# A change to a kernel

A Trainium2 kernel in Tile. Each change is traced through the code before it is run; then its result is given, and at the end why.

## The kernel

This version passes the check below.

~~~python
from collections import deque
from contextlib import ExitStack
import concourse.bass as bass
import concourse.tile as tile
from concourse import mybir
from concourse.masks import make_identity
from concourse._compat import with_exitstack
F32 = mybir.dt.float32
AF = mybir.ActivationFunctionType
ALU = mybir.AluOpType
AX = mybir.AxisListType
PSUM = bass.MemoryType.PSUM
@with_exitstack
def kernel_body(
    ctx: ExitStack,
    tc: tile.TileContext,
    x: bass.AP,
    w1t: bass.AP,
    b1: bass.AP,
    a1: bass.AP,
    w2t: bass.AP,
    b2: bass.AP,
    a2: bass.AP,
    wat: bass.AP,
    ba: bass.AP,
    aa: bass.AP,
    m0: bass.AP,
    m1: bass.AP,
    m2: bass.AP,
    m3: bass.AP,
    c0: bass.AP,
    c1: bass.AP,
    c2: bass.AP,
    c3: bass.AP,
    f0: bass.AP,
    f1: bass.AP,
    f2: bass.AP,
    out: bass.AP,
):
    nc = tc.nc
    B, C, H, W = x.shape
    N = H * W
    CR = w1t.shape[1]
    F = 512
    NB = N // F
    NC = NB // 2
    R = C // 3
    STEPS = 16
    IMG = NB * STEPS
    LEAD = STEPS + 6
    last = B * IMG
    xv = x.rearrange("b (r g) y z -> b r g (y z)", g=3)
    ov = out.rearrange("b (r g) y z -> b r g (y z)", g=3)
    const = ctx.enter_context(tc.tile_pool(name="const", bufs=1))
    xpool = ctx.enter_context(tc.tile_pool(name="xpool", bufs=3))
    xin = ctx.enter_context(tc.tile_pool(name="xin", bufs=2))
    vpool = ctx.enter_context(tc.tile_pool(name="vpool", bufs=NC + 2))
    fold = ctx.enter_context(tc.tile_pool(name="fold", bufs=1))
    kpool = ctx.enter_context(tc.tile_pool(name="kpool", bufs=2))
    work = ctx.enter_context(tc.tile_pool(name="work", bufs=1))
    small = ctx.enter_context(tc.tile_pool(name="small", bufs=2))
    dens = ctx.enter_context(tc.tile_pool(name="dens", bufs=1))
    ps_sc = ctx.enter_context(tc.tile_pool(name="ps_sc", bufs=1, space=PSUM))
    ps_mx = ctx.enter_context(tc.tile_pool(name="ps_mx", bufs=1, space=PSUM))
    ps_b = ctx.enter_context(tc.tile_pool(name="ps_b", bufs=1, space=PSUM))
    turns = []
    for i in range(2):
        turn = ps_b.tile([128, 2, F], F32, tag=f"b{i}", name=f"b{i}")
        turns.append(turn)
    ctx.enter_context(tc.manual_schedule())
    def load(t, b, c):
        for s in range(2):
            at = s * N // 2 + c * F
            nc.sync.dma_start(out=t[R * s : R * s + R], in_=xv[b, :, :, at : at + F])
    xi = {}
    free = {"xi": 2, "xc": 3}
    def visit(b, c, what):
        free["xi"] -= 1
        t = xin.tile([128, 3, F], F32, tag="xi", name=f"xi_{what}_{b}_{c}")
        load(t, b, c)
        xi[what, b, c] = t
    def leave(b, c, what):
        free["xi"] += 1
        xi.pop((what, b, c))
    visit(0, 0, "st")
    visit(0, 1, "st")
    ident = const.tile([128, 128], F32, name="ident")
    make_identity(nc, ident)
    gavg = const.tile([128, 128], F32, name="gavg")
    gq = gavg.rearrange("p (s a b) -> p s a b", s=2, b=2)
    idq = ident.rearrange("p (s a b) -> p s a b", s=2, b=2)
    gs = const.tile([128, R // 2], F32, name="gs")
    nc.vector.tensor_tensor(gs, idq[:, 0, :, 0], idq[:, 0, :, 1], ALU.add)
    nc.vector.tensor_tensor(gs, gs, idq[:, 1, :, 0], ALU.add)
    nc.vector.tensor_tensor(gs, gs, idq[:, 1, :, 1], ALU.add)
    nc.vector.tensor_scalar(gs, gs, 0.25, None, ALU.mult)
    for s in range(2):
        for i in range(2):
            nc.vector.tensor_copy(gq[:, s, :, i], gs)
    slope = const.tile([128, 3], F32, name="slope")
    for i, a in enumerate((a1, a2, aa)):
        nc.scalar.dma_start(out=slope[:, i : i + 1], in_=a.partition_broadcast(128))
    nslope = const.tile([128, 3], F32, name="nslope")
    nc.vector.tensor_scalar(nslope, slope, -1.0, None, ALU.mult)
    w1r = const.tile([128, 3, 128], F32, name="w1r")
    w2r = const.tile([128, 3, 128], F32, name="w2r")
    wa_sb = const.tile([128, 3, C], F32, name="wa_sb")
    bq = const.tile([128, 2], F32, name="bq")
    bk = const.tile([128, 2], F32, name="bk")
    ba_row = const.tile([128, C], F32, name="ba_row")
    one_row = const.tile([128, 128], F32, name="one_row")
    for t in (w1r, w2r, bq, ba_row, one_row):
        nc.vector.memset(t, 0.0)
    nc.vector.memset(one_row[0:1], 1.0)
    nc.vector.memset(one_row[R : R + 1], 1.0)
    nc.vector.tensor_reduce(out=bk[:, 0:1], in_=ident[:, CR::32], axis=AX.X, op=ALU.add)
    for k in range(4):
        nc.scalar.dma_start(out=bq[32 * k : 32 * k + CR, 0:1], in_=b1.unsqueeze(1))
        nc.scalar.dma_start(out=bk[32 * k : 32 * k + CR, 0:1], in_=b2.unsqueeze(1))
    for t in (bq, bk):
        nc.vector.tensor_scalar(t[:, 1:2], t[:, 0:1], -1.0, None, ALU.mult)
    bufs = []
    for i in range(17):
        buf = dens.tile([128, 2 * F], F32, tag=f"d{i}", name=f"d{i}")
        bufs.append(buf)
    st = bufs[0]
    s1 = st[:, 0 : 3 * CR].rearrange("p (g o) -> p g o", g=3)
    s2 = st[:, 3 * CR : 6 * CR].rearrange("p (g o) -> p g o", g=3)
    sa = st[:, 6 * CR : 6 * CR + 3 * C].rearrange("p (g o) -> p g o", g=3)
    sb = st[:, 6 * CR + 3 * C : 6 * CR + 4 * C]
    for s in range(2):
        p = slice(R * s, R * s + R)
        nc.scalar.dma_start(out=s1[p], in_=w1t.rearrange("(r g) o -> r g o", g=3))
        nc.scalar.dma_start(out=s2[p], in_=w2t.rearrange("(r g) o -> r g o", g=3))
        nc.scalar.dma_start(out=sa[p], in_=wat.rearrange("(r g) o -> r g o", g=3))
        nc.scalar.dma_start(out=sb[R * s : R * s + 1], in_=ba.unsqueeze(0))
    for k in range(4):
        at = slice(32 * k, 32 * k + CR)
        nc.vector.tensor_copy(w1r[:, :, at], s1)
        p = slice(R * (k % 2), R * (k % 2) + R)
        nc.vector.tensor_copy(w2r[p, :, at], s2[p])
    for g in range(3):
        nc.vector.tensor_copy(
            wa_sb[:, g, :].rearrange("p (h r) -> p h r", h=3),
            sa[:, g, :].rearrange("p (r h) -> p h r", h=3),
        )
    for s in range(2):
        p = slice(R * s, R * s + 1)
        nc.vector.tensor_copy(
            ba_row[p].rearrange("p (h r) -> p h r", h=3),
            sb[p].rearrange("p (r h) -> p h r", h=3),
        )
    negmax = const.tile([128, 4, 128], F32, name="negmax")
    nc.gpsimd.memset(negmax, 0.0)
    mm = const.tile([128, 3, 24], F32, name="mm")
    cb = const.tile([128, 3, 10], F32, name="cb")
    ff = const.tile([128, 3, 9], F32, name="ff")
    for src, dst, at, n in (
        (m0, mm, 0, 3), (m1, mm, 3, 9), (m2, mm, 12, 9), (m3, mm, 21, 3),
        (c0, cb, 0, 3), (c1, cb, 3, 3), (c2, cb, 6, 3), (c3, cb, 9, 1),
        (f0, ff, 0, 3), (f1, ff, 3, 3), (f2, ff, 6, 3),
    ):
        for s in range(2):
            nc.scalar.dma_start(
                out=dst[R * s : R * s + R, :, at : at + n],
                in_=src.rearrange("(r g) i j -> r g (i j)", g=3),
            )
    wsp = const.tile([128, 3, 24], F32, name="wsp")
    tf = const.tile([128, 3, 9], F32, name="tf")
    la = const.tile([128, 3, 3], F32, name="la")
    lb = const.tile([128, 3, 3], F32, name="lb")
    lc = const.tile([128, 3, 9], F32, name="lc")
    sp = bufs[1][:, 0:432].rearrange("p (a g n) -> p a g n", a=6, g=3)
    e = sp[:, 0]
    nc.vector.scalar_tensor_tensor(e, mm, -1.0, mm, ALU.mult, ALU.max)
    nc.scalar.activation(e, e, AF.Exp, scale=-1.0)
    d = sp[:, 1]
    nc.vector.tensor_scalar(d, e, 2.0, None, ALU.add)
    nc.vector.reciprocal(d, d)
    s = sp[:, 2]
    nc.vector.tensor_tensor(s, e, d, ALU.mult)
    z = sp[:, 3]
    nc.vector.tensor_tensor(z, s, s, ALU.mult)
    p = sp[:, 4]
    nc.vector.tensor_scalar(p, z, 1.0 / 15.0, None, ALU.mult)
    for k in (13.0, 11.0, 9.0, 7.0, 5.0, 3.0):
        nc.vector.scalar_tensor_tensor(p, p, 1.0 / k, z, ALU.add, ALU.mult)
    nc.vector.scalar_tensor_tensor(p, p, 1.0, s, ALU.add, ALU.mult)
    nc.vector.tensor_scalar(d, mm, 0.0, None, ALU.max)
    nc.vector.scalar_tensor_tensor(wsp, p, 2.0, d, ALU.mult, ALU.add)
    nc.scalar.activation(tf, ff, AF.Tanh)
    q = sp[:, 5, :, 0:3]
    nc.vector.tensor_copy(lb, cb[:, :, 3:6])
    for j in range(3):
        w1j = wsp[:, :, 3 + j : 12 : 3]
        nc.vector.tensor_tensor(
            lc[:, :, j::3], w1j, tf[:, :, j : j + 1].to_broadcast([128, 3, 3]), ALU.mult
        )
        nc.vector.tensor_tensor(
            q, w1j, cb[:, :, j : j + 1].to_broadcast([128, 3, 3]), ALU.mult
        )
        nc.vector.tensor_tensor(lb, lb, q, ALU.add)
        dst = q if j else la
        nc.vector.tensor_tensor(
            dst, w1j, wsp[:, :, j : j + 1].to_broadcast([128, 3, 3]), ALU.mult
        )
        if j:
            nc.vector.tensor_tensor(la, la, q, ALU.add)
    wx = const.tile([128, 3, 2, 3], F32, name="wx")
    bx = const.tile([128, 2, 3, 2, 3], F32, name="bx")
    nc.vector.tensor_copy(wx[:, :, 0, :], wsp[:, :, 0:3])
    nc.vector.tensor_copy(wx[:, :, 1, :], la)
    for i, k in enumerate((-0.5, 0.5)):
        nc.vector.scalar_tensor_tensor(
            bx[:, i, :, 0, :], wsp[:, :, 0:3], k, cb[:, :, 0:3], ALU.mult, ALU.add
        )
        nc.vector.scalar_tensor_tensor(bx[:, i, :, 1, :], la, k, lb, ALU.mult, ALU.add)
    due = {}
    now = [0]
    def at(t, fn, cost=0.0, act=0.0):
        due.setdefault(max(t, now[0]), []).append((fn, cost, act))
    credit = {"DVE": 0.0, "ACT": 0.0}
    units = deque()
    jobs = deque()
    guest = [0]
    stream = [False]
    loads = deque()
    def job(parts, first=False):
        hold = max(k for k, _, _, _, reads in parts if reads)
        (jobs.appendleft if first else jobs.append)((hold, parts))
    def misc():
        return turns[(now[0] // STEPS + 1) % 2]
    def request(kind, fn):
        loads.append((kind, fn))
    def run_due(t):
        todo = due.get(t, [])
        i = 0
        while i < len(todo):
            fn, cost, act = todo[i]
            fn()
            credit["DVE"] -= cost
            credit["ACT"] -= act
            i += 1
        due.pop(t, None)
    def work_off(t, rate):
        now[0] = t
        run_due(t)
        while jobs and guest[0] <= t:
            hold, parts = jobs[0]
            p = t % STEPS
            if stream[0] and (p < 3 or p + hold > STEPS - 2):
                break
            jobs.popleft()
            guest[0] = t + hold
            for k, fn, cost, act, _ in parts:
                at(t + k, fn, cost, act)
            run_due(t)
        held = set()
        for kind, fn in list(loads):
            if free[kind] > 0 and kind not in held:
                loads.remove((kind, fn))
                fn()
            else:
                held.add(kind)
        density_step(t, rate)
    stats = {}
    norms = {}
    def norm_stat(key, k, src):
        if key not in stats:
            stats[key] = small.tile(
                [128, 24, 6], F32, tag="st", bufs=3, name=f"st_{key[0]}_{key[1]}"
            )
        nc.vector.bn_stats(stats[key][:, k, :], src)
    def norm_end(key, n, t, then=None):
        nm = f"{key[0]}_{key[1]}"
        cell = {}
        def first():
            mv = cell["mv"] = small.tile([128, 2], F32, tag="mv", name=f"mv_{nm}")
            nc.vector.bn_aggr(mv, stats.pop(key)[:, 0:n, :])
        def mean():
            pm = cell["pm"] = misc()
            nc.tensor.matmul(pm[:, 0, 0:2], lhsT=gavg, rhs=cell["mv"], start=True, stop=True)
        def second():
            mv, pm = cell["mv"], cell["pm"]
            res = cell["res"] = small.tile([128, 2], F32, tag="nrm", bufs=4, name=f"nrm_{nm}")
            nc.vector.tensor_copy(res, pm[:, 0, 0:2])
            dv = cell["dv"] = small.tile([128, 2], F32, tag="dv", name=f"dv_{nm}")
            nc.vector.tensor_tensor(dv[:, 0:1], mv[:, 0:1], res[:, 0:1], ALU.subtract)
            nc.vector.tensor_tensor(dv[:, 0:1], dv[:, 0:1], dv[:, 0:1], ALU.mult)
            nc.vector.tensor_copy(dv[:, 1:2], dv[:, 0:1])
        def variance():
            pm = cell["pm"]
            nc.tensor.matmul(pm[:, 1, 0:2], lhsT=gavg, rhs=cell["dv"], start=True, stop=True)
        def third():
            res, pm = cell["res"], cell["pm"]
            ve = cell["ve"] = small.tile([128, 1], F32, tag="ve", name=f"ve_{nm}")
            nc.vector.tensor_tensor(ve, res[:, 1:2], pm[:, 1, 0:1], ALU.add)
            nc.vector.tensor_scalar(ve, ve, 1e-5, None, ALU.add)
            at(now[0] + 1, root, 0.0, 2.8)
            at(now[0] + 2, fourth, 1.5)
        def root():
            sq = cell["sq"] = small.tile([128, 1], F32, tag="sq", name=f"sq_{nm}")
            nc.scalar.activation(sq, cell["ve"], AF.Sqrt)
        def fourth():
            res, ve, sq = cell["res"], cell["ve"], cell["sq"]
            rq = small.tile([128, 1], F32, tag="rq", name=f"rq_{nm}")
            nc.vector.reciprocal(rq, sq)
            nc.vector.tensor_tensor(rq, rq, ve, ALU.mult)
            nc.vector.tensor_tensor(rq, rq, sq, ALU.add)
            nc.vector.tensor_scalar(rq, rq, 0.5, None, ALU.mult)
            nc.vector.reciprocal(res[:, 1:2], rq)
            norms[key] = res
            if key[1] == 1:
                nmr = small.tile([128, 1], F32, tag="nmr", name=f"nmr_{nm}")
                nc.vector.scalar_tensor_tensor(
                    nmr, res[:, 0:1], -1.0, res[:, 1:2], ALU.mult, ALU.mult
                )
                wn = small.tile([128, 3, 2, 3], F32, tag="wn", name=f"wn_{nm}")
                nc.vector.tensor_scalar(wn, wx, res[:, 1:2], None, ALU.mult)
                bn = small.tile([128, 2, 3, 2, 3], F32, tag="bn", name=f"bn_{nm}")
                for i in range(2):
                    nc.vector.scalar_tensor_tensor(
                        bn[:, i].rearrange("p a b c -> p (a b c)"),
                        wx.rearrange("p a b c -> p (a b c)"), nmr,
                        bx[:, i].rearrange("p a b c -> p (a b c)"), ALU.mult, ALU.add,
                    )
                norms[key] = wn, bn
            if then:
                then()
        def begin():
            job([
                (0, mean, 0.0, 0.0, True), (1, second, 0.8, 0.0, True),
                (2, variance, 0.0, 0.0, True), (3, third, 0.4, 0.0, True),
            ])
        at(t, first, 0.4)
        at(t + 1, begin)
    wf = {}
    def weights(b, then):
        res = norms[b, 0]
        cell = {}
        def scale():
            for k, src, n in (("q", w1r, 2), ("k", w2r, 1), ("v", wa_sb, 1)):
                d = wf[k, b] = fold.tile(
                    [128, 3, src.shape[2]], F32, tag=f"w{k}", bufs=n, name=f"w{k}_{b}"
                )
                nc.scalar.activation(d, src, AF.Copy, scale=res[:, 1:2])
            mb = cell["mb"] = fold.tile([128, 128], F32, tag="mb", name=f"mb_{b}")
            nc.vector.tensor_copy(mb, res[:, 0:1].to_broadcast([128, 128]))
        def products():
            pf = cell["pf"] = misc()
            p = slice(0, R)
            for g in range(3):
                nc.tensor.matmul(
                    pf[:, 0, 0:2], lhsT=wf["q", b][p, g, :], rhs=res[p, 0:2],
                    start=g == 0, stop=g == 2,
                )
            for g in range(3):
                nc.tensor.matmul(
                    pf[:, 0, 2:4], lhsT=wf["k", b][:, g, :], rhs=res[:, 0:2],
                    start=g == 0, stop=g == 2,
                )
            for g in range(3):
                nc.tensor.matmul(
                    pf[:, 1, 0:C], lhsT=cell["mb"][p], rhs=wf["v", b][p, g, :],
                    start=g == 0, stop=g == 2,
                )
        def offsets():
            pf = cell["pf"]
            for k, src, at_, n in (("bq", bq, 0, 2), ("bk", bk, 2, 1)):
                d = wf[k, b] = fold.tile([128, 2], F32, tag=k, bufs=n, name=f"{k}_{b}")
                nc.vector.tensor_tensor(
                    d[:, 0:1], src[:, 0:1], pf[:, 0, at_ : at_ + 1], ALU.subtract
                )
                nc.vector.tensor_scalar(d[:, 1:2], d[:, 0:1], -1.0, None, ALU.mult)
            d = wf["ba", b] = fold.tile([128, C], F32, tag="ba", name=f"ba_{b}")
            nc.vector.tensor_tensor(d, ba_row, pf[:, 1, 0:C], ALU.subtract)
            then()
        at(now[0] + 1, scale, 0.3, 2.0)
        at(now[0] + 3, lambda: job([
            (0, products, 0.0, 0.0, True), (1, offsets, 1.0, 0.0, True),
        ]))
    kt = {}
    vt = {}
    qt = {}
    def prelu(dst, src, nm, bias, nslope):
        n = 1
        for k in src.shape[1:]:
            n *= k
        parts = []
        def first():
            for i in range(2):
                u = work.tile([128, 768], F32, tag=f"pr{i}", name=f"pr{i}_{nm}")
                parts.append(u)
            for u, sign, k in zip(parts, (1.0, -1.0), (0, 1)):
                u = u[bias[1], 0:n] if bias else u[:, 0:n]
                if len(src.shape) == 3:
                    u = u.rearrange("p (a n) -> p a n", a=src.shape[1])
                if bias:
                    nc.scalar.activation(
                        u, src, AF.Relu, bias=bias[0][bias[1], k : k + 1], scale=sign
                    )
                else:
                    nc.scalar.activation(u, src, AF.Relu, scale=sign)
        def last():
            for i, d in enumerate(dst):
                m = n // len(dst)
                a, c_ = (
                    u[bias[1] if bias else slice(0, 128), m * i : m * i + m] for u in parts
                )
                if len(d.shape) == 3:
                    a, c_ = (u.rearrange("p (a n) -> p a n", a=d.shape[1]) for u in (a, c_))
                nc.vector.scalar_tensor_tensor(d, c_, nslope, a, ALU.mult, ALU.add)
        return first, last
    def keys(b, c, what, done=None):
        t = xi[what, b, c]
        cell = {}
        def begin():
            if b not in kt:
                kt[b] = kpool.tile([128, N // 4], F32, tag="k", name=f"k_{b}")
            pk = misc()
            for g in range(3):
                nc.tensor.matmul(
                    pk[:, 0, :], lhsT=wf["k", b][:, g, :], rhs=t[:, g, :], start=g == 0, stop=g == 2
                )
            p = slice(64 * (c % 2), 64 * (c % 2) + 64)
            u = (c // 2) * F
            cell["first"], cell["last"] = prelu(
                [kt[b][p, u : u + F]], pk[p, 0, :], f"k_{b}_{c}", (wf["bk", b], p), nslope[p, 1:2]
            )
            if done:
                done()
        job([
            (0, begin, 0.0, 0.0, True), (1, lambda: cell["first"](), 0.0, 1.4, True),
            (2, lambda: cell["last"](), 0.75, 0.0, False),
        ])
    def queries(b, c, what, done=None):
        t = xi[what, b, c]
        every = slice(0, 128)
        cell = {}
        def begin():
            q = qt[b, c] = work.tile([128, 2, F], F32, tag="q", bufs=2, name=f"q_{b}_{c}")
            pq = cell["pq"] = misc()
            for g in range(3):
                for s in range(2):
                    p = slice(R * s, R * s + R)
                    nc.tensor.matmul(
                        pq[:, s, :], lhsT=wf["q", b][p, g, :], rhs=t[p, g, :],
                        start=g == 0, stop=g == 2,
                    )
            for s in range(2):
                half(s)
            if done:
                done()
        def half(s):
            cell[s] = prelu(
                [qt[b, c][:, s, :]], cell["pq"][:, s, :], f"q_{b}_{c}_{s}", (wf["bq", b], every),
                nslope[:, 0:1],
            )
        job([
            (0, begin, 0.0, 0.0, True),
            (1, lambda: cell[0][0](), 0.0, 1.4, True), (2, lambda: cell[0][1](), 0.75, 0.0, False),
            (2, lambda: cell[1][0](), 0.0, 1.4, True), (3, lambda: cell[1][1](), 0.75, 0.0, False),
        ])
    def values(b, c, i, what, done=None):
        t = xi[what, b, c]
        cell = {}
        def begin():
            if (b, c) not in vt:
                v = vt[b, c] = vpool.tile([128, 2, 4, C + 1], F32, tag="v", name=f"v_{b}_{c}")
                nc.gpsimd.memset(v[:, :, :, C : C + 1], 1.0)
            v = vt[b, c]
            pv = misc()
            for j in range(2):
                k = 2 * i + j
                for g in range(4):
                    for s in range(2):
                        p = slice(R * s, R * s + R)
                        nc.tensor.matmul(
                            pv[:, s, j * C : j * C + C],
                            lhsT=t[p, g, k * 128 : k * 128 + 128] if g < 3 else one_row[p],
                            rhs=wf["v", b][p, g, :] if g < 3 else wf["ba", b][p],
                            start=g == 0, stop=g == 3,
                        )
            cell["first"], cell["last"] = prelu(
                [v[:, s, 2 * i : 2 * i + 2, 0:C] for s in range(2)],
                pv[:, :, 0 : 2 * C], f"v_{b}_{c}_{i}", None, nslope[:, 2:3],
            )
            if done:
                done()
        job([
            (0, begin, 0.0, 0.0, True), (1, lambda: cell["first"](), 0.0, 1.62, True),
            (2, lambda: cell["last"](), 1.2, 0.0, False),
        ])
    rowmax = {}
    def tile_of(q, n, j):
        a = (n % 2) * 256 + (j % 2) * 128
        return q[:, j // 2, a : a + 128]
    def max_step(m):
        b, n, i = m // IMG, m % IMG // STEPS, m % STEPS
        if b >= B:
            return
        if i == 0:
            rowmax[b, n] = small.tile([128, 4, 4], F32, tag="rm", bufs=3, name=f"rm_{b}_{n}")
        j, k = divmod(i, 4)
        sc = ps_mx.tile([128, 2, F], F32, tag="mx", name=f"mx_{b}_{n}_{i}")
        for s in range(2):
            g = 2 * (k % 2) + s
            r = slice(32 * g, 32 * g + CR)
            u = (k // 2) * F
            nc.tensor.matmul(
                sc[:, s, :], lhsT=tile_of(qt[b, n // 2], n, j)[r], rhs=kt[b][r, u : u + F],
                start=True, stop=True,
            )
        nc.vector.tensor_reduce(
            out=rowmax[b, n][:, j, k : k + 1], in_=sc, axis=AX.XY, op=ALU.max
        )
        if i == STEPS - 1:
            max_end(b, n)
    def max_end(b, n):
        rm = small.tile([128, 4], F32, tag="rn", name=f"rn_{b}_{n}")
        nm = negmax
        cell = {}
        def collect():
            nc.vector.tensor_reduce(
                out=rm, in_=rowmax.pop((b, n)), axis=AX.X, op=ALU.max, negate=True
            )
            nc.vector.tensor_copy(nm[:, :, CR::32], rm.unsqueeze(2).to_broadcast([128, 4, 4]))
        def turn():
            pt = cell["pt"] = misc()
            for t in range(4):
                nc.tensor.transpose(pt[:, 0, t * 128 : (t + 1) * 128], nm[:, t, :], ident)
        def add():
            u = (n % 2) * 256
            q = qt[b, n // 2][:, :, u : u + 256]
            nc.vector.tensor_tensor(
                q, q, cell["pt"][:, 0, :].rearrange("p (s t) -> p s t", s=2), ALU.add
            )
        def begin():
            job([(0, turn, 0.0, 0.0, True), (1, add, 0.7, 0.0, True)], first=True)
        at(now[0], collect, 0.4)
        at(now[0] + 1, begin)
    ex = {}
    acc = {}
    xc = {}
    loaded = {}
    def scores(t):
        b, n, p = t // IMG, t % IMG // STEPS, t % STEPS
        sc = ps_sc.tile([128, 2, F], F32, tag="sc", name=f"sc_{b}_{n}_{p}")
        e = ex[t] = work.tile([128, 2, F], F32, tag="e", bufs=2, name=f"e_{b}_{n}_{p}")
        u = (n % 2) * 256
        for s in range(2):
            g = 2 * (p % 2) + s
            r = slice(32 * g, 32 * g + CR + 1)
            k = (p // 2) * 128
            nc.tensor.matmul(
                sc[:, s, :], lhsT=kt[b][r, k : k + 128], rhs=qt[b, n // 2][r, :, u : u + 256],
                start=True, stop=True,
            )
        return lambda: nc.scalar.activation(e, sc, AF.Exp)
    def attend(t):
        b, n, p = t // IMG, t % IMG // STEPS, t % STEPS
        if p == 0:
            acc[b, n] = turns[(b * NB + n) % 2].rearrange("p a (j c) -> p (a j) c", j=2)
        a, e = acc[b, n], ex.pop(t)
        v = vt[b, 2 * (p // 8) + p % 2]
        for s in range(2):
            for j in range(4):
                nc.tensor.matmul(
                    a[:, j, 0 : C + 1], lhsT=e[:, s, j * 128 : j * 128 + 128],
                    rhs=v[:, s, p // 2 % 4, :],
                    start=p == 0 and s == 0 and j % 2 == 0, stop=p == STEPS - 1 and s == 1,
                    skip_group_check=True,
                )
        if p == STEPS - 1:
            finish(b, n, t)
    def finish(b, n, t):
        a = acc.pop((b, n))
        rc = small.tile([128, 4], F32, tag="rc", name=f"rc_{b}_{n}")
        o = work.tile([128, 2, 3, 2, R], F32, tag="o", name=f"o_{b}_{n}")
        cell = {}
        def invert():
            nc.vector.reciprocal(rc, a[:, :, C])
        def evacuate():
            for j in range(4):
                dst = o[:, j % 2, :, j // 2, :]
                src = a[:, j, 0:C].rearrange("p (g r) -> p g r", g=3)
                if j % 2:
                    nc.vector.tensor_scalar(dst, src, rc[:, j : j + 1], None, ALU.mult)
                else:
                    nc.scalar.activation(dst, src, AF.Copy, scale=rc[:, j : j + 1])
        def turn():
            po = cell["po"] = misc().rearrange("p a (j c) -> p (a j) c", j=2)
            for k in range(2):
                for g in range(3):
                    nc.tensor.transpose(
                        po[:, g, k * 128 : k * 128 + 128],
                        o[:, k, g].rearrange("p s r -> p (s r)"), ident,
                    )
        u = slice((n % 4) * 256, (n % 4) * 256 + 256)
        def residual():
            xcc = xc[b, n // 4]
            nc.vector.tensor_tensor(xcc[:, :, u], xcc[:, :, u], cell["po"][:, 0:3, :], ALU.add)
            at(now[0] + 1, stat, 1.3)
        def stat():
            for g in range(3):
                norm_stat((b, 1), 3 * n + g, xc[b, n // 4][:, g, u])
            if n == NB - 1:
                norm_end((b, 1), 3 * NB, now[0] + 1, lambda: density(b))
        def begin():
            if now[0] >= loaded.get((b, n // 4), 2 * last):
                job([(0, turn, 0.0, 0.0, True), (1, residual, 1.0, 0.0, True)], first=True)
            else:
                at(now[0] + 1, begin)
        at(t + 1, invert, 0.2)
        at(t + 2, evacuate, 0.85, 0.85)
        at(t + 4, begin)
    ACT_RATE = 3.2
    COST = {"DVE": 1.22, "ACT": 1.23, "TANH": 1.05}
    zs = {}
    class Unit:
        def __init__(self, b, c, g, s):
            self.key = b, c, g, s
            self.at = {}
            self.buf = {}
            self.todo = {"DVE": deque(), "ACT": deque()}
            self.left = {"l": 6, "t": 9, "z": 1}
            self.held = {"l": 0, "t": 0, "z": 0}
            add = self.add
            for i in range(3):
                add("ACT", ("t", 0, i), [], self.tanh0, makes="t")
                add("ACT", ("l", 1, i), [], self.linear, makes="l")
            for i in range(3):
                for j in range(3):
                    add(
                        "DVE", ("mix", i, j), [("t", 0, j), ("l", 1, i)], self.mix,
                        frees=("t", 0, j) if i == 2 else None,
                    )
                add("ACT", ("t", 1, i), [("mix", i, 2)], self.tanh, makes="t")
            for i in range(3):
                add("DVE", ("gate", 1, i), [("t", 1, i)], self.gate, frees=("t", 1, i))
            for i in range(3):
                add("ACT", ("l", 2, i), [("gate", 1, 0)], self.scaled, makes="l")
                for j in (1, 2):
                    add("DVE", ("add", 2, i, j), [("gate", 1, j), ("l", 2, i)], self.more)
                add("ACT", ("t", 2, i), [("add", 2, i, 2)], self.tanh, makes="t")
            for i in range(3):
                add("DVE", ("gate", 2, i), [("t", 2, i)], self.gate, frees=("t", 2, i))
            add("ACT", ("l", 3, 0), [("gate", 2, 0)], self.scaled, makes="z")
            for j in (1, 2):
                add("DVE", ("add", 3, 0, j), [("gate", 2, j), ("l", 3, 0)], self.more)
        def add(self, eng, name, after, fn, makes=None, frees=None):
            self.todo[eng].append((name, after, fn, makes, frees))
        def name(self, k):
            return "_".join(str(i) for i in (*k, *self.key))
        def take(self, k, kind):
            self.left[kind] -= 1
            self.held[kind] += 1
            self.buf[k] = bufs.pop(0)
            if kind == "z":
                zs[self.key] = self.buf[k]
        def give(self, k):
            self.held[k[0]] -= 1
            bufs.append(self.buf[k])
        def src(self):
            b, c, g, s = self.key
            return xc[b, c][:, g, :]
        def tanh0(self, k):
            b, c, g, s = self.key
            wn, bn = norms[b, 1]
            i = k[2]
            nc.scalar.activation(
                self.buf[k], self.src(), AF.Tanh, bias=bn[:, s, g, 0, i : i + 1],
                scale=wn[:, g, 0, i : i + 1],
            )
        def linear(self, k):
            b, c, g, s = self.key
            wn, bn = norms[b, 1]
            i = k[2]
            nc.scalar.activation(
                self.buf[k], self.src(), AF.Identity, bias=bn[:, s, g, 1, i : i + 1],
                scale=wn[:, g, 1, i : i + 1],
            )
        def tanh(self, k):
            nc.scalar.activation(self.buf[k], self.buf["l", k[1], k[2]], AF.Tanh)
        def scaled(self, k):
            g = self.key[2]
            n, i = k[1], k[2]
            w = 3 + 9 * (n - 1) + 3 * i
            nc.scalar.activation(
                self.buf[k], self.buf["l", n - 1, 0], AF.Identity,
                bias=cb[:, g, 3 * n + i : 3 * n + i + 1], scale=wsp[:, g, w : w + 1],
            )
        def stt(self, dst, src, factor):
            nc.vector.scalar_tensor_tensor(dst, src, factor, dst, ALU.mult, ALU.add)
        def mix(self, k):
            g, i, j = self.key[2], k[1], k[2]
            self.stt(self.buf["l", 1, i], self.buf["t", 0, j], lc[:, g, 3 * i + j : 3 * i + j + 1])
        def gate(self, k):
            g, n, i = self.key[2], k[1], k[2]
            f = 3 * n + i
            self.stt(self.buf["l", n, i], self.buf["t", n, i], tf[:, g, f : f + 1])
        def more(self, k):
            g, n, i, j = self.key[2], *k[1:]
            w = 3 + 9 * (n - 1) + 3 * i + j
            self.stt(self.buf["l", n, i], self.buf["l", n - 1, j], wsp[:, g, w : w + 1])
            if (n, i, j) == (2, 2, 2):
                for q in range(3):
                    self.give(("l", 1, q))
            if (n, j) == (3, 2):
                for q in range(3):
                    self.give(("l", 2, q))
                b, c, g, s = self.key
                if s == 1:
                    ending(b, c, g)
        def need(self):
            most = dict(self.left, t=max(0, min(self.left["t"], 1 - self.held["t"])))
            return sum(most.values())
        def step(self, eng, t, older):
            todo = self.todo[eng]
            while todo and credit[eng] > 0:
                name, after, fn, makes, frees = todo[0]
                if any(self.at.get(a, t) >= t for a in after if eng == "ACT" or a[0] in "lt"):
                    return
                if makes and len(bufs) <= sum(u.need() for u in older) + len(endings):
                    return
                todo.popleft()
                if makes:
                    self.take(name, makes)
                fn(name)
                self.at[name] = t
                if frees:
                    self.give(frees)
                credit[eng] -= COST["TANH" if name[0] == "t" and name[1] else eng]
    def density_step(t, rate):
        credit["DVE"] = min(credit["DVE"] + rate, 2 * rate)
        act = ACT_RATE if t < last else rate
        credit["ACT"] = min(credit["ACT"] + act, act)
        for eng in ("ACT", "DVE"):
            for n in range(min(3, len(units))):
                units[n].step(eng, t, list(units)[:n])
        while units and not units[0].todo["DVE"]:
            units.popleft()
    def density(b):
        for c in range(2):
            for g in range(3):
                for s in range(2):
                    units.append(Unit(b, c, g, s))
    endings = []
    def ending(b, c, g):
        z = [zs.pop((b, c, g, i)) for i in range(2)]
        cell = {}
        def total():
            if not bufs:
                at(now[0] + 1, total)
                return
            endings.pop()
            t = now[0]
            s = cell["s"] = bufs.pop(0)
            nc.gpsimd.tensor_tensor(s, z[0], z[1], ALU.add)
            at(t + 2, signs, 0.0, 1.1)
            at(t + 4, sigmoids, 0.0, 4.7)
            at(t + 6, size, 0.0, 1.1)
            at(t + 7, store, 1.3)
        def signs():
            s = cell["s"]
            nc.scalar.activation(s, s, AF.Sign, scale=-1.0)
            for i in range(2):
                nc.gpsimd.tensor_tensor(z[i], z[i], s, ALU.mult)
            bufs.append(s)
        def sigmoids():
            for i in range(2):
                nc.scalar.activation(z[i], z[i], AF.Sigmoid)
            nc.gpsimd.tensor_tensor(z[0], z[1], z[0], ALU.subtract)
            bufs.append(z[1])
        def size():
            nc.scalar.activation(z[0], z[0], AF.Abs)
        def store():
            x_ = xc[b, c][:, g, :]
            nc.vector.scalar_tensor_tensor(x_, z[0], 1e-6, x_, ALU.max, ALU.add)
            bufs.append(z[0])
            for i in range(2):
                k = i * N // 2 + c * 2 * F
                nc.sync.dma_start(
                    out=ov[b, :, g, k : k + 2 * F], in_=x_[R * i : R * i + R]
                )
            if g == 2:
                xc.pop((b, c))
                free["xc"] += 1
        endings.append(0)
        at(now[0] + 1, total)
    def look(b, c, t, then):
        def begin():
            visit(b, c, "st")
            for g in range(3):
                at(now[0] + 3 + 2 * g, lambda g=g: stat(g), 0.7)
        def stat(g):
            norm_stat((b, 0), 3 * c + g, xi["st", b, c][:, g, :])
            if g == 2:
                leave(b, c, "st")
                then()
        at(t, lambda: request("xi", begin))
    def use(b, c, what, t, k, q, v):
        left = [k + q + 2 * v]
        def done():
            left[0] -= 1
            if not left[0]:
                leave(b, c, what)
        def begin():
            visit(b, c, what)
            at(now[0] + 4, work)
        def work():
            if k:
                keys(b, c, what, done)
            if q:
                queries(b, c, what, done)
            if v:
                for i in range(2):
                    values(b, c, i, what, done)
        at(t, lambda: request("xi", begin))
    def prepare(b, t):
        seen = []
        def then():
            seen.append(0)
            if len(seen) == NC:
                norm_end((b, 0), 3 * NC, now[0] + 1, lambda: weights(b, normed))
        def normed():
            for c in range(NC):
                use(b, c, "kv", max(now[0], t + 56 + 12 * c), 1, 0, c < 2)
            use(b, 0, "q", t + 97, 0, 1, 0)
        for c in range(NC):
            look(b, c, t + 4 + 12 * c, then)
        for c in (2, 3):
            use(b, c, "v", t + 112 + 6 * (c - 2), 0, 0, 1)
    def within(b, t):
        for c in range(1, NC):
            use(b, c, "q", t + 32 * (c - 1), 0, 1, 0)
        for c in range(2):
            def fetch(c=c):
                free["xc"] -= 1
                t = xpool.tile([128, 3, 2, F], F32, tag="xc", name=f"xc_{b}_{c}")
                for i in range(2):
                    load(t[:, :, i, :], b, 2 * c + i)
                xc[b, c] = t.rearrange("p g a n -> p g (a n)")
                loaded[b, c] = now[0] + 4
            at(t + 64 * c + 6, lambda fetch=fetch: request("xc", fetch))
    for c in range(NC):
        if c >= 2:
            visit(0, c, "st")
        for g in range(3):
            norm_stat((0, 0), 3 * c + g, xi["st", 0, c][:, g, :])
        leave(0, c, "st")
    def settle():
        while jobs or any(k <= now[0] + 8 for k in due):
            work_off(now[0], 0.0)
            now[0] += 1
    norm_end((0, 0), 3 * NC, 0, lambda: weights(0, lambda: None))
    settle()
    for c in range(NC):
        use(0, c, "kv", now[0], 1, c == 0, 1)
        settle()
    for m in range(LEAD):
        max_step(m)
        settle()
    assert not due and not loads
    now[0] = 0
    guest[0] = 0
    stream[0] = True
    RATE = 4.5
    scores(0)()
    for t in range(last):
        b = t // IMG
        if t % IMG == 0:
            within(b, t)
            if b + 1 < B:
                prepare(b + 1, t)
        now[0] = t
        run = scores(t + 1) if t + 1 < last else None
        max_step(t + LEAD)
        if run:
            run()
        attend(t)
        work_off(t, RATE - 1.215)
    t = last
    while due or units or jobs or loads:
        work_off(t, RATE)
        t += 1
def kernel(**inputs):
    import numpy as _np
    import concourse.bacc as _bacc
    import concourse.tile as _tile
    from concourse import mybir as _mybir
    from concourse.bass_utils import run_bass_kernel_spmd as _run
    given = [
        ("x", inputs["x"]),
        ("w1t", inputs["L0_conv_w1"].T),
        ("b1", inputs["L0_conv_b1"]),
        ("a1", inputs["L0_conv_a1"]),
        ("w2t", inputs["L0_conv_w2"].T),
        ("b2", inputs["L0_conv_b2"]),
        ("a2", inputs["L0_conv_a2"]),
        ("wat", inputs["L0_conv_wa"].T),
        ("ba", inputs["L0_conv_ba"]),
        ("aa", inputs["L0_conv_aa"]),
    ]
    for name in ("m0", "m1", "m2", "m3", "b0", "b1", "b2", "b3", "f0", "f1", "f2"):
        given.append((f"den_{name}", inputs[f"L1_conv_{name}"]))
    nc = _bacc.Bacc("TRN2", target_bir_lowering=False, num_devices=1)
    arrays, args = {}, []
    for name, a in given:
        a = _np.ascontiguousarray(a)
        arrays[f"in_{name}_dram"] = a
        args.append(nc.dram_tensor(f"in_{name}_dram", a.shape, _mybir.dt.from_np(a.dtype), kind="ExternalInput").ap())
    shape, dtype = (inputs["x"].shape, "float32")
    dt = _mybir.dt.from_np(_np.dtype(dtype))
    args.append(nc.dram_tensor("out_0_dram", shape, dt, kind="ExternalOutput").ap())
    with _tile.TileContext(nc) as tc:
        kernel_body(tc, *args)
    r = _run(nc, [arrays], core_ids=[0])
    return r.results[0]["out_0_dram"]
~~~

## The check

Each version is built for the chip and then run in the instruction-level simulator with its race detector on. The run must end, and the outputs must be finite and agree with the reference within bounds. A version can fail by a data race, a semaphore race, a deadlock, NaN or inf, wrong values, a read of memory that it has not written, or a refusal by the build. The simulator fills memory that was never written with NaN and refuses most reads of bytes that still belong to an earlier tile. Tile gives a tile its slot at its first write; tiles of one tag take their slots in the order in which the code first writes them, while other ready work may be reordered; a deadlock over slots is found when the kernel is built.

## Change 1, to the kernel above

~~~diff
--- before.py
+++ after.py
@@ -54,7 +54,7 @@
     const = ctx.enter_context(tc.tile_pool(name="const", bufs=1))
     xpool = ctx.enter_context(tc.tile_pool(name="xpool", bufs=3))
     xin = ctx.enter_context(tc.tile_pool(name="xin", bufs=2))
-    vpool = ctx.enter_context(tc.tile_pool(name="vpool", bufs=NC + 2))
+    vpool = ctx.enter_context(tc.tile_pool(name="vpool", bufs=1))
     fold = ctx.enter_context(tc.tile_pool(name="fold", bufs=1))
     kpool = ctx.enter_context(tc.tile_pool(name="kpool", bufs=2))
     work = ctx.enter_context(tc.tile_pool(name="work", bufs=1))
@@ -217,8 +217,8 @@
         nc.vector.scalar_tensor_tensor(bx[:, i, :, 1, :], la, k, lb, ALU.mult, ALU.add)
     due = {}
     now = [0]
-    def at(t, fn, cost=0.0, act=0.0):
-        due.setdefault(max(t, now[0]), []).append((fn, cost, act))
+    def at(t, fn, cost=0.0, act=0.0, pe=0.0):
+        due.setdefault(max(t, now[0]), []).append((fn, cost, act, pe))
     credit = {"DVE": 0.0, "ACT": 0.0}
     units = deque()
     jobs = deque()
@@ -226,7 +226,7 @@
     stream = [False]
     loads = deque()
     def job(parts, first=False):
-        hold = max(k for k, _, _, _, reads in parts if reads)
+        hold = max(p[0] + p[5] for p in parts)
         (jobs.appendleft if first else jobs.append)((hold, parts))
     def misc():
         return turns[(now[0] // STEPS + 1) % 2]
@@ -236,10 +236,10 @@
         todo = due.get(t, [])
         i = 0
         while i < len(todo):
-            fn, cost, act = todo[i]
+            fn, cost, act, pe = todo[i]
             fn()
-            credit["DVE"] -= cost
-            credit["ACT"] -= act
+            credit["DVE"] += pe - cost
+            credit["ACT"] += pe - act
             i += 1
         due.pop(t, None)
     def work_off(t, rate):
@@ -248,12 +248,12 @@
         while jobs and guest[0] <= t:
             hold, parts = jobs[0]
             p = t % STEPS
-            if stream[0] and (p < 3 or p + hold > STEPS - 2):
+            if stream[0] and (p < 4 or p + hold > STEPS - 1):
                 break
             jobs.popleft()
             guest[0] = t + hold
-            for k, fn, cost, act, _ in parts:
-                at(t + k, fn, cost, act)
+            for k, fn, cost, act, pe, _ in parts:
+                at(t + k, fn, cost, act, pe)
             run_due(t)
         held = set()
         for kind, fn in list(loads):
@@ -329,8 +329,8 @@
                 then()
         def begin():
             job([
-                (0, mean, 0.0, 0.0, True), (1, second, 0.8, 0.0, True),
-                (2, variance, 0.0, 0.0, True), (3, third, 0.4, 0.0, True),
+                (0, mean, 0.0, 0.0, 0.4, 0), (1, second, 0.8, 0.0, 0.0, 0),
+                (2, variance, 0.0, 0.0, 0.4, 0), (3, third, 0.4, 0.0, 0.0, 1),
             ])
         at(t, first, 0.4)
         at(t + 1, begin)
@@ -377,10 +377,15 @@
             then()
         at(now[0] + 1, scale, 0.3, 2.0)
         at(now[0] + 3, lambda: job([
-            (0, products, 0.0, 0.0, True), (1, offsets, 1.0, 0.0, True),
+            (0, products, 0.0, 0.0, 2.0, 0), (1, offsets, 1.0, 0.0, 0.0, 1),
         ]))
     kt = {}
     vt = {}
+    vtiles = []
+    for i in range(NC + 2):
+        v = vpool.tile([128, 2, 4, C + 1], F32, tag=f"v{i}", name=f"v{i}")
+        nc.gpsimd.memset(v[:, :, :, C : C + 1], 1.0)
+        vtiles.append(v)
     qt = {}
     def prelu(dst, src, nm, bias, nslope):
         n = 1
@@ -430,8 +435,8 @@
             if done:
                 done()
         job([
-            (0, begin, 0.0, 0.0, True), (1, lambda: cell["first"](), 0.0, 1.4, True),
-            (2, lambda: cell["last"](), 0.75, 0.0, False),
+            (0, begin, 0.0, 0.0, 2.6, 0), (1, lambda: cell["first"](), 0.0, 1.4, 0.0, 0),
+            (2, lambda: cell["last"](), 0.75, 0.0, 0.0, -1),
         ])
     def queries(b, c, what, done=None):
         t = xi[what, b, c]
@@ -457,18 +462,16 @@
                 nslope[:, 0:1],
             )
         job([
-            (0, begin, 0.0, 0.0, True),
-            (1, lambda: cell[0][0](), 0.0, 1.4, True), (2, lambda: cell[0][1](), 0.75, 0.0, False),
-            (2, lambda: cell[1][0](), 0.0, 1.4, True), (3, lambda: cell[1][1](), 0.75, 0.0, False),
+            (0, begin, 0.0, 0.0, 2.6, 0), (1, lambda: cell[0][0](), 0.0, 1.4, 0.0, 0),
+            (2, lambda: cell[0][1](), 0.75, 0.0, 0.0, 0),
+            (2, lambda: cell[1][0](), 0.0, 1.4, 0.0, 0),
+            (3, lambda: cell[1][1](), 0.75, 0.0, 0.0, -1),
         ])
     def values(b, c, i, what, done=None):
         t = xi[what, b, c]
         cell = {}
         def begin():
-            if (b, c) not in vt:
-                v = vt[b, c] = vpool.tile([128, 2, 4, C + 1], F32, tag="v", name=f"v_{b}_{c}")
-                nc.gpsimd.memset(v[:, :, :, C : C + 1], 1.0)
-            v = vt[b, c]
+            v = vt[b, c] = vtiles[(NC * b + c) % len(vtiles)]
             pv = misc()
             for j in range(2):
                 k = 2 * i + j
@@ -488,8 +491,8 @@
             if done:
                 done()
         job([
-            (0, begin, 0.0, 0.0, True), (1, lambda: cell["first"](), 0.0, 1.62, True),
-            (2, lambda: cell["last"](), 1.2, 0.0, False),
+            (0, begin, 0.0, 0.0, 2.8, 0), (1, lambda: cell["first"](), 0.0, 1.62, 0.0, 0),
+            (2, lambda: cell["last"](), 1.2, 0.0, 0.0, -1),
         ])
     rowmax = {}
     def tile_of(q, n, j):
@@ -536,7 +539,7 @@
                 q, q, cell["pt"][:, 0, :].rearrange("p (s t) -> p s t", s=2), ALU.add
             )
         def begin():
-            job([(0, turn, 0.0, 0.0, True), (1, add, 0.7, 0.0, True)], first=True)
+            job([(0, turn, 0.0, 0.0, 0.8, 0), (1, add, 0.7, 0.0, 0.0, 1)], first=True)
         at(now[0], collect, 0.4)
         at(now[0] + 1, begin)
     ex = {}
@@ -576,25 +579,25 @@
     def finish(b, n, t):
         a = acc.pop((b, n))
         rc = small.tile([128, 4], F32, tag="rc", name=f"rc_{b}_{n}")
-        o = work.tile([128, 2, 3, 2, R], F32, tag="o", name=f"o_{b}_{n}")
+        o = [
+            work.tile([128, 3, 2, R], F32, tag=f"o{k}", name=f"o{k}_{b}_{n}") for k in range(2)
+        ]
         cell = {}
         def invert():
             nc.vector.reciprocal(rc, a[:, :, C])
-        def evacuate():
-            for j in range(4):
-                dst = o[:, j % 2, :, j // 2, :]
-                src = a[:, j, 0:C].rearrange("p (g r) -> p g r", g=3)
-                if j % 2:
-                    nc.vector.tensor_scalar(dst, src, rc[:, j : j + 1], None, ALU.mult)
-                else:
-                    nc.scalar.activation(dst, src, AF.Copy, scale=rc[:, j : j + 1])
+        def evacuate(k):
+            for j in (k, k + 2):
+                nc.scalar.activation(
+                    o[k][:, :, j // 2, :], a[:, j, 0:C].rearrange("p (g r) -> p g r", g=3),
+                    AF.Copy, scale=rc[:, j : j + 1],
+                )
         def turn():
             po = cell["po"] = misc().rearrange("p a (j c) -> p (a j) c", j=2)
             for k in range(2):
                 for g in range(3):
                     nc.tensor.transpose(
                         po[:, g, k * 128 : k * 128 + 128],
-                        o[:, k, g].rearrange("p s r -> p (s r)"), ident,
+                        o[k][:, g].rearrange("p s r -> p (s r)"), ident,
                     )
         u = slice((n % 4) * 256, (n % 4) * 256 + 256)
         def residual():
@@ -608,13 +611,14 @@
                 norm_end((b, 1), 3 * NB, now[0] + 1, lambda: density(b))
         def begin():
             if now[0] >= loaded.get((b, n // 4), 2 * last):
-                job([(0, turn, 0.0, 0.0, True), (1, residual, 1.0, 0.0, True)], first=True)
+                job([(0, turn, 0.0, 0.0, 1.3, 0), (1, residual, 1.0, 0.0, 0.0, 1)], first=True)
             else:
                 at(now[0] + 1, begin)
         at(t + 1, invert, 0.2)
-        at(t + 2, evacuate, 0.85, 0.85)
-        at(t + 4, begin)
-    ACT_RATE = 3.2
+        for k in range(2):
+            at(t + 2 + k, lambda k=k: evacuate(k), 0.0, 0.85)
+        at(t + 5, begin)
+    ACT_RATE = 2.9
     COST = {"DVE": 1.22, "ACT": 1.23, "TANH": 1.05}
     zs = {}
     class Unit:
@@ -865,7 +869,7 @@
     now[0] = 0
     guest[0] = 0
     stream[0] = True
-    RATE = 4.5
+    RATE = 4.1
     scores(0)()
     for t in range(last):
         b = t // IMG
~~~

### Trace

1. The hunks, in order.
- `vpool` goes to `bufs=1`.
- `at` and `run_due` gain a `pe` credit.
- `hold` becomes the maximum of `p[0] + p[5]`.
- The job window becomes `p < 4 or p + hold > STEPS - 1`.
- All job lists get six fields.
- Six persistent `vtiles` (tags `v0`..`v5`) are made, with column `C` set once. `values` picks `vtiles[(NC * b + c) % 6]`.
- `o` splits into tags `o0` and `o1`. `evacuate(k)` runs on ScalarE only, at `t+2` and `t+3`. `begin` moves to `t+5`.
- `ACT_RATE` becomes 2.9 and `RATE` 4.1.

2. Sizes. `s in range(2)` over 128 partitions gives R=64 and C=192. `attend` indexes `vt` chunks 0..3, so NC=4, NB=8, IMG=128, LEAD=22. B is not printed. Value tiles took six slots before and take six tags of one slot now. `o0` and `o1` are 1536 B each, against 3072 B for `o`. The SBUF total is unchanged.

3. Holds, old to new:
- `norm_end` 3 to 4; `weights`, `max_end` and `finish` 1 to 2.
- `keys` stays 1: max(0, 1, 2-1). `values` stays 1.
- `queries` stays 2: max(0, 1, 2, 2, 3-1).

Every tuple has six fields and the loop unpacks six. Plain `at` calls default `pe`.

4. Can a job reuse `misc()` before the previous job has read it? `guest[0] = t + hold`, and `work_off` calls `run_due(t)` before the job loop. The last PSUM read of each job sits at offset 3, 1, 1, 1, 1, 1 and 2, in the order of step 3. Each offset is at most the hold, so the read is traced before the next job's matmul.
The `work` tags `pr0`/`pr1`: `keys` starts at t, `first` is at t+1 and `last` at t+2. The next job starts at t+1, and its `first` is appended to `due[t+2]` after that `last`. For `queries`, `last` of half 1 at t+3 precedes the next `first` in the same list, so the single slot is released in trace order.

5. Does a job meet the accumulator in `turns`? In block m, `attend` uses `turns[m % 2]` and `misc()` gives `turns[(m+1) % 2]`, which holds block m-1's result.
- `finish` runs at p=15. `invert` falls at p=0, `evacuate(0)` at p=1 and `evacuate(1)` at p=2. Jobs start from p=4, after all three reads.
- At the far end `p + hold <= 15`. A `keys` job at p=14 reads PSUM at p=15. `work_off` at p=15 is traced before `attend` at the next p=0. The part at p=0 (`last`) reads SBUF only.
- In the tail, `stream[0]` stays true and `misc()` follows the same phase.

Both edges hold.

6. The accumulation flags. `start` is set for `j % 2 == 0` at p=0, s=0, one per bank. The Trainium skill, "PSUM — Partial Sum Buffer", states that such a matmul clears the written bits of its whole bank on the quadrants it writes, so j=1 and j=3 overwrite. Step 5 shows no job matmul lands in that tile during its block, so no open group is cleared.

7. `evacuate(k)` writes `o[k][:, :, 0, :]` from j=k and `o[k][:, :, 1, :]` from j=k+2. The old `o[:, j % 2, :, j // 2, :]` is the same mapping. `turn` reads `o[k][:, g]` as `[128, 128]`, fully written. ScalarE may read PSUM, and `rc[:, j : j + 1]` is written by `invert` first.
The slot of `o0`: block n-1's `begin` comes at p=4 and queues `first=True`. An earlier job delays it by at most hold 4, so `turn` is traced well before the next `evacuate(0)`. The `loaded` gate for n=0 needs the request at t+6 plus 4, and `begin` comes at t+20. A free `xc` slot depends on the density units, covered in step 11.

8. Deadline of `max_end`. With m = t + 22, i=15 falls at p=9. `collect` runs in that step's `run_due`, and `begin` at p=10 puts the job in front. The first score of that block is `scores(t + 1)` at p=15, traced before `work_off(15)`, so `add` must come by p=14.
- Worst blocker: `norm_end`, started at p=9 with `guest` at 13. Then 13+2=15 is allowed, `turn` runs at 13 and `add` at 14, one step in hand.
- A job started at p=10 cannot go ahead, since `run_due` queues `max_end` first.
- The `finish` job has normally left at p=4 to 8.

The deadline is met on every path.

9. The persistent value tiles. Tile no longer guards reuse by slot, so a write traced before the old reads would give wrong values. Image b uses indices 4b+c mod 6.
- b=0 uses 0..3, b=1 uses 4, 5, 0, 1, and b=2 uses 2..5.
- For image b+1, c=0,1 take the two tiles that image b does not use. They are written from t+56, long after image b-1's last `attend`.
- c=2,3 take the tiles of (b,0) and (b,1). `attend` reads `vt[b, 2 * (p // 8) + p % 2]`, so chunk 0 is last read at p=6 and chunk 1 at p=7 of block 7, that is t+118 and t+119.

10. When are they overwritten? `use(b, 2, "v", t + 112)` requests at 112 at the earliest, and `work` follows at 116 (p=4).
- i=0 starts at 116 at the earliest, and its `last` then writes `v[:, s, 0:2, 0:C]` at 118, in `work_off` after `attend(118)`.
- i=1 starts at 117 and writes at 119, again at the earliest.
- c=3 requests at 118, works at 122 and writes from 124 at the earliest.

The earliest write follows the last read in trace order, and delays only push it later. Tile orders the write behind the matmul reads.
Are they too late? Chunk 2 is read at t+136 and chunk 3 at t+137, with rows 2:4 at t+140. After `max_end` at 122, the c=3 jobs start at 124 and 125. `prelu` writes only `0:C`, so the ones column set at creation stays.

11. Other deadlines under the shifted window. Starts run p=4..14 for hold 1, against 3..13 before, so capacity is similar, less about two steps per block.
- `qt[b, c]` is first needed at t + 32c - 22. It is requested at t + 32(c-1) and worked at +4. For c=1 the job comes at p=4, with no `finish` job for b=0.
- For later images the `finish` job takes p=4..6, `queries` starts at 6, and `last` falls at 9, before `max_step` reads at p=10. A further job of hold 2 or more ahead would push half 0 late. At blocks 0, 2 and 4, the candidates are `norm_end((b,1))`, queued after `stat` at p=6 or later, and the `keys` jobs from t+60 on.
- Block 4: `keys` c=0 with its values runs near 60..62, with a leftover at about 70. `queries` for c=3 then starts near 70 to 71, with half 0 done by 73 and half 1 needed only at j=2, p=2 of the next block. This is tight, and it depends on `xi` slots.
- `q` of image b+1 is requested at 97 and worked at 101, against a need at 106. `keys` c=3 (92+4) waits for p=4 and takes 102, so `queries` starts at 103. Half 0 is written at 105 and half 1 at 106, needed at 114. That is in time.
- Density credit: the lower rates are offset by the `pe` credit. Credit changes only the order, since `after`, `bufs` and `free["xc"]` gate each step. A slow density pass would delay `loaded`, but three `xc` slots leave slack.

12. Weighing. No certain fault was found. The riskiest new access is the write into the tile of (b,0) at t+118 at the earliest, closed by `attend(t)` preceding `work_off(t, ...)` and by `at(now[0] + 4, work)`. The possible faults are a late `queries` write (an unwritten read) and a late `xc` fetch holding `o0`. Neither followed from the counts. The forecast is a pass.

Verdict before the run: it passes the check (chance of passing: 77 in 100).

### Result

The version read memory that it had not written, or went out of bounds.

~~~text
RuntimeError: Attempt to read data for sbuf tensor q_0_3_2152 (id: 236) accessed memory that's potentially conflicting with
  - q_0_1_763 (line 446, id: 114)
~~~

## Trying a fix

`q_0_3` sits in `q_0_1`'s slot (two bufs), and bytes still `q_0_1`'s were read: `max_step(96)`, at t=74, reads half 0 first. Step 11 omits the `weights` job. `norm_end((1,0))` starts at 54, so `products` is queued at 62, where p=14 and its new hold 2 give 16 > 15. At 68 the `finish` job goes first and holds until 70, then `products` until 72. `queries(0, 3)`, queued at 68, starts at 72 and writes half 0 in `work_off(74)`, after the read. The two holds raised to 2 and the later window set this off. Half 0 must be written by 73. Shortening the `weights` hold instead would queue image 1's keys and values ahead, so the late query must go first.

~~~diff
--- before.py
+++ after.py
@@ -467,5 +467,5 @@
             (2, lambda: cell[1][0](), 0.0, 1.4, 0.0, 0),
             (3, lambda: cell[1][1](), 0.75, 0.0, 0.0, -1),
-        ])
+        ], first=c == NC - 1)
     def values(b, c, i, what, done=None):
         t = xi[what, b, c]
~~~

`queries(0, 3)` now starts at 68 and writes its halves at 70 and 71, before t=74. `finish` moves to 70 and `products` to 72; `max_end` still starts at 74. Image 1's keys and values then run from 77, and its query 0 writes half 0 at 105, one step before its use. Other queries keep their order, so `norm_end((b, 1))` is not delayed. The main remaining risk is a density pass too slow for the `xc` fetch of chunk 1. Chance of passing: 72 in 100.

The patched version passed the check.

The run confirms that putting the query ahead clears the reported read and that the `xc` gate did not fail; it was not run on a chip. The patch cures this fault: only `queries` for `c == NC - 1` goes first, and `finish` and `products` start two steps later. It enforces no deadline. `queries(b + 1, 0)` keeps its place with, by count, half 0 traced in the last step before its use, so one more job ahead of it would make it late.

## Why change 1 failed

A read must be traced after the write that fills its bytes; `max_step` runs at a fixed step, before `work_off`. In the original kernel only timing protected these lines: `weights` ran at 60 and `queries` at 71, so half 0 fell at 73, with no slack.

Chip, not run: one partial row maximum would likely come from stale queries. That only shifts the softmax, so it harms only if `Exp` leaves its range.

The trace in hindsight. Step 11 went wrong: "`keys` c=0 with its values runs near 60..62 ... `queries` for c=3 then starts near 70 to 71, with half 0 done by 73". It assumed that `normed` fires near t+56 and never timed the chain `look`, `norm_end`, `weights`.

The hold of 2 was already in step 3, and `at(now[0] + 3, ...)` in `weights` gives the step at which the job queues. `normed` then fires at 71 in the failing version, so no `keys` job exists at 60. The tightness came from the job queue, not from "`xi` slots".

Step 8's "one step in hand" is also wrong: by its own count `add` must come by p=14 and comes at p=14, so nothing is spare, though that deadline is still met. Step 9's "written from t+56" is only a lower bound. Step 12 named the late `queries` write but dismissed it on step 11's estimates. Its second suspicion, a late `xc` fetch, keeps the same `loaded` gate in the patched version, and no run shows it failing.

To carry over. When a change lengthens holds or moves the start window of a trace-time job queue, replay the queue step by step along each chain of dependent jobs. A job that misses the window carries into the next block and can delay writes whose readers run at a fixed step.
